# Pacing of the indirect row gathers in the three edge passes (GpSimd queue, `on_the_way` and `gathers`)

A Trainium2 kernel in raw Bass, reviewed for correctness before it was run.

## The reference

~~~python
import numpy as np
import jax
import jax.numpy as jnp
def _softmax(x, axis=-1):
    return jax.nn.softmax(x, axis=axis)
def _gelu(x):
    return jax.nn.gelu(x, approximate=True)
def _silu(x):
    return jax.nn.silu(x)
def _sigmoid(x):
    return jax.nn.sigmoid(x)
def _layernorm(x, axis=-1, eps=1e-05):
    m = jnp.mean(x, axis=axis, keepdims=True)
    v = jnp.var(x, axis=axis, keepdims=True)
    return (x - m) / jnp.sqrt(v + eps)
def _scatter_add(tgt, idx, src, axis=0):
    return tgt.at[idx].add(src)
def _segment_sum(src, seg, n):
    return jax.ops.segment_sum(src, seg, n)
kernel_name = 'mk_gnn_resnorm_d4_gnn_r8_adf535'
def setup_inputs(seed: int=0):
    np.random.seed(seed)
    _w = jnp.asarray
    def _rec_inputs():
        import jax
        import jax.numpy as jnp
        _gk = jax.random.key(seed)
        x = -0.000202 + 1 * jax.random.normal(jax.random.fold_in(_gk, 1), (12500, 64), jnp.float32)
        src = jax.random.randint(jax.random.fold_in(_gk, 2), (400000,), 0, 12500, jnp.int32)
        dst = jnp.minimum((12500 * jax.random.uniform(jax.random.fold_in(_gk, 3), (400000,)) ** 2.0).astype(jnp.int32), 99999)
        _o = jnp.argsort(dst, stable=True)
        src = src[_o]
        dst = dst[_o]
        edge_attr_64 = 0.000189758 + 1.00013 * jax.random.normal(jax.random.fold_in(_gk, 13), (400000, 64), jnp.float32)
        edge_type_8 = jax.random.randint(jax.random.fold_in(_gk, 15), (400000,), 0, 8, jnp.int32)
        node_type_4 = jax.random.randint(jax.random.fold_in(_gk, 16), (12500,), 0, 4, jnp.int32)
        return (x, src, dst, edge_attr_64, edge_type_8, node_type_4)
    x, src, dst, edge_attr_64, edge_type_8, node_type_4 = _rec_inputs()
    def _L0_gnn_setup():
        import jax, jax.numpy as jnp
        import numpy as np
        N_NODES = 12500
        N_EDGES = 200000
        IN_CH = 64
        OUT_CH = 64
        key = jax.random.key(seed)
        ks = jax.random.split(key, 6)
        x = jax.random.normal(ks[0], (N_NODES, IN_CH), dtype=jnp.float32)
        edge_index = jax.random.randint(ks[1], (2, N_EDGES), 0, N_NODES, dtype=jnp.int64)
        W1 = jax.random.normal(ks[2], (2 * IN_CH, OUT_CH), dtype=jnp.float32) * (1.0 / np.sqrt(2 * IN_CH))
        b1 = jnp.zeros((OUT_CH,), dtype=jnp.float32)
        W2 = jax.random.normal(ks[3], (OUT_CH, OUT_CH), dtype=jnp.float32) * (1.0 / np.sqrt(OUT_CH))
        b2 = jnp.zeros((OUT_CH,), dtype=jnp.float32)
        return {'x': x, 'edge_index': edge_index, 'W1': W1, 'b1': b1, 'W2': W2, 'b2': b2}
    _L0_gnn_all = _L0_gnn_setup()
    _L0_gnn_in = {k: v for k, v in _L0_gnn_all.items() if k in ('W1', 'b1', 'W2', 'b2')}
    del _L0_gnn_all
    def _L1_gnn_setup():
        import jax, jax.numpy as jnp
        import numpy as np
        N_NODES = 6250
        N_EDGES = 100000
        N_GRAPHS = 128
        D = 64
        key = jax.random.key(seed)
        ks = jax.random.split(key, 8)
        x = jax.random.normal(ks[0], (N_NODES, D), dtype=jnp.float32)
        edge_index = jax.random.randint(ks[1], (2, N_EDGES), 0, N_NODES, dtype=jnp.int64)
        edge_attr = jax.random.normal(ks[2], (N_EDGES, D), dtype=jnp.float32)
        u = jax.random.normal(ks[3], (N_GRAPHS, D), dtype=jnp.float32)
        batch = jnp.sort(jax.random.randint(ks[4], (N_NODES,), 0, N_GRAPHS, dtype=jnp.int64))
        W1 = jax.random.normal(ks[5], (3 * D, D), dtype=jnp.float32) * (1.0 / np.sqrt(3 * D))
        b1 = jnp.zeros((D,), dtype=jnp.float32)
        W2 = jax.random.normal(ks[6], (D, D), dtype=jnp.float32) * (1.0 / np.sqrt(D))
        b2 = jnp.zeros((D,), dtype=jnp.float32)
        return {'x': x, 'edge_index': edge_index, 'edge_attr': edge_attr, 'u': u, 'batch': batch, 'W1': W1, 'b1': b1, 'W2': W2, 'b2': b2}
    _L1_gnn_all = _L1_gnn_setup()
    _L1_gnn_in = {k: v for k, v in _L1_gnn_all.items() if k in ('u', 'W1', 'b1', 'W2', 'b2')}
    del _L1_gnn_all
    def _L2_gnn_setup():
        import jax, jax.numpy as jnp
        import numpy as np
        N_NODES = 12500
        N_EDGES = 125000
        D_IN = 64
        D_OUT = 64
        GROUPS = 3
        key = jax.random.key(seed)
        ks = jax.random.split(key, 7)
        feature = jax.random.normal(ks[0], (N_NODES, D_IN), dtype=jnp.float32)
        src = jax.random.randint(ks[1], (N_EDGES,), 0, N_NODES)
        dst = jax.random.randint(ks[2], (N_EDGES,), 0, N_NODES)
        W_gc = jax.random.normal(ks[3], (D_IN, GROUPS), dtype=jnp.float32)
        b_gc = jax.random.normal(ks[4], (1, GROUPS), dtype=jnp.float32)
        W_lin = jax.random.normal(ks[5], (D_OUT, D_IN), dtype=jnp.float32) * (1.0 / np.sqrt(D_IN))
        b_lin = jax.random.normal(ks[6], (D_OUT,), dtype=jnp.float32) * 0.01
        return {'feature': feature, 'src': src, 'dst': dst, 'W_gc': W_gc, 'b_gc': b_gc, 'W_lin': W_lin, 'b_lin': b_lin}
    _L2_gnn_all = _L2_gnn_setup()
    _L2_gnn_in = {k: v for k, v in _L2_gnn_all.items() if k in ('W_gc', 'b_gc', 'W_lin', 'b_lin')}
    del _L2_gnn_all
    def _L3_gnn_setup():
        import jax, jax.numpy as jnp
        import numpy as np
        N, E = (5000, 80000)
        IN, H, HS = (64, 4, 16)
        NT, ET = (4, 8)
        def typed_linear(x, W, types):
            out = jnp.zeros((x.shape[0], W.shape[-1]), x.dtype)
            for t in range(W.shape[0]):
                out = out + jnp.where((types == t)[:, None], x @ W[t], 0.0)
            return out
        def typed_head_linear(z, W, types):
            out = jnp.zeros_like(z)
            for t in range(W.shape[1]):
                out = out + jnp.where((types == t)[:, None, None], jnp.einsum('ehd,hdo->eho', z, W[:, t]), 0.0)
            return out
        key = jax.random.key(seed)
        ks = jax.random.split(key, 12)
        x = jax.random.normal(ks[0], (N, IN), jnp.float32)
        ntype = jax.random.randint(ks[1], (N,), 0, NT)
        etype = jax.random.randint(ks[2], (E,), 0, ET)
        src = jax.random.randint(ks[3], (E,), 0, N)
        dst = jax.random.randint(ks[4], (E,), 0, N)
        s_in = 1.0 / np.sqrt(IN).astype(np.float32)
        s_hs = 1.0 / np.sqrt(HS).astype(np.float32)
        s_m = 1.0 / np.sqrt(H * HS).astype(np.float32)
        Wk = jax.random.normal(ks[5], (NT, IN, H * HS), jnp.float32) * s_in
        Wq = jax.random.normal(ks[6], (NT, IN, H * HS), jnp.float32) * s_in
        Wv = jax.random.normal(ks[7], (NT, IN, H * HS), jnp.float32) * s_in
        Wa = jax.random.normal(ks[8], (NT, H * HS, H * HS), jnp.float32) * s_m
        rel_att = jax.random.normal(ks[9], (H, ET, HS, HS), jnp.float32) * s_hs
        rel_msg = jax.random.normal(ks[10], (H, ET, HS, HS), jnp.float32) * s_hs
        rel_pri = jnp.ones((H, ET), jnp.float32)
        return {'x': x, 'ntype': ntype, 'etype': etype, 'src': src, 'dst': dst, 'Wk': Wk, 'Wq': Wq, 'Wv': Wv, 'Wa': Wa, 'rel_att': rel_att, 'rel_msg': rel_msg, 'rel_pri': rel_pri}
    _L3_gnn_all = _L3_gnn_setup()
    _L3_gnn_in = {k: v for k, v in _L3_gnn_all.items() if k in ('Wk', 'Wq', 'Wv', 'Wa', 'rel_att', 'rel_msg', 'rel_pri')}
    del _L3_gnn_all
    return {'x': x, 'src': src, 'dst': dst, 'edge_attr_64': edge_attr_64, 'edge_type_8': edge_type_8, 'node_type_4': node_type_4, 'L0_gnn_W1': _L0_gnn_in['W1'], 'L0_gnn_b1': _L0_gnn_in['b1'], 'L0_gnn_W2': _L0_gnn_in['W2'], 'L0_gnn_b2': _L0_gnn_in['b2'], 'L1_gnn_u': _L1_gnn_in['u'], 'L1_gnn_W1': _L1_gnn_in['W1'], 'L1_gnn_b1': _L1_gnn_in['b1'], 'L1_gnn_W2': _L1_gnn_in['W2'], 'L1_gnn_b2': _L1_gnn_in['b2'], 'L2_gnn_W_gc': _L2_gnn_in['W_gc'], 'L2_gnn_b_gc': _L2_gnn_in['b_gc'], 'L2_gnn_W_lin': _L2_gnn_in['W_lin'], 'L2_gnn_b_lin': _L2_gnn_in['b_lin'], 'L3_gnn_Wk': _L3_gnn_in['Wk'], 'L3_gnn_Wq': _L3_gnn_in['Wq'], 'L3_gnn_Wv': _L3_gnn_in['Wv'], 'L3_gnn_Wa': _L3_gnn_in['Wa'], 'L3_gnn_rel_att': _L3_gnn_in['rel_att'], 'L3_gnn_rel_msg': _L3_gnn_in['rel_msg'], 'L3_gnn_rel_pri': _L3_gnn_in['rel_pri']}
def reference(x, src, dst, edge_attr_64, edge_type_8, node_type_4, L0_gnn_W1, L0_gnn_b1, L0_gnn_W2, L0_gnn_b2, L1_gnn_u, L1_gnn_W1, L1_gnn_b1, L1_gnn_W2, L1_gnn_b2, L2_gnn_W_gc, L2_gnn_b_gc, L2_gnn_W_lin, L2_gnn_b_lin, L3_gnn_Wk, L3_gnn_Wq, L3_gnn_Wv, L3_gnn_Wa, L3_gnn_rel_att, L3_gnn_rel_msg, L3_gnn_rel_pri):
    import jax
    import jax.numpy as jnp
    def _L0_gnn_ref(x, edge_index, W1, b1, W2, b2):
        import jax, jax.numpy as jnp
        import numpy as np
        N_NODES = 12500
        N_EDGES = 200000
        IN_CH = 64
        OUT_CH = 64
        src = edge_index[0]
        dst = edge_index[1]
        x_i = x[dst]
        x_j = x[src]
        edge_features = jnp.concatenate([x_i, x_j - x_i], axis=-1)
        h = jax.nn.relu(edge_features @ W1 + b1)
        edge_messages = h @ W2 + b2
        out = jax.ops.segment_max(edge_messages, dst, num_segments=x.shape[0])
        return jnp.where(jnp.isfinite(out), out, jnp.zeros_like(out))
    def _L1_gnn_ref(x, edge_index, edge_attr, u, batch, W1, b1, W2, b2):
        import jax, jax.numpy as jnp
        import numpy as np
        N_NODES = 6250
        N_EDGES = 100000
        N_GRAPHS = 128
        D = 64
        n_nodes = x.shape[0]
        src = edge_index[0]
        sums = jax.ops.segment_sum(edge_attr, src, num_segments=n_nodes)
        cnt = jax.ops.segment_sum(jnp.ones((edge_attr.shape[0],), edge_attr.dtype), src, num_segments=n_nodes)
        v_e = sums / jnp.maximum(cnt, 1.0)[:, None]
        comb = jnp.concatenate([x, v_e, u[batch]], axis=1)
        h = jax.nn.relu(comb @ W1 + b1)
        out = jax.nn.relu(h @ W2 + b2)
        return out
    def _L2_gnn_ref(feature, src, dst, W_gc, b_gc, W_lin, b_lin):
        import jax, jax.numpy as jnp
        import numpy as np
        N_NODES = 12500
        N_EDGES = 125000
        D_IN = 64
        D_OUT = 64
        GROUPS = 3
        N = feature.shape[0]
        msg_sum = jax.ops.segment_sum(feature[src], dst, num_segments=N)
        deg = jax.ops.segment_sum(jnp.ones_like(src, dtype=feature.dtype), dst, num_segments=N)
        h = jnp.where(deg[:, None] > 0, msg_sum / jnp.maximum(deg, 1.0)[:, None], 0.0)
        ge = jax.nn.relu(h @ W_gc + b_gc)
        top = jnp.max(ge, axis=-1, keepdims=True)
        mask = (ge == top).astype(h.dtype)
        h = h * jnp.sum(mask, axis=-1, keepdims=True)
        return h @ W_lin.T + b_lin
    def _L3_gnn_ref(x, ntype, etype, src, dst, Wk, Wq, Wv, Wa, rel_att, rel_msg, rel_pri):
        import jax, jax.numpy as jnp
        import numpy as np
        N, E = (5000, 80000)
        IN, H, HS = (64, 4, 16)
        NT, ET = (4, 8)
        def typed_linear(x, W, types):
            out = jnp.zeros((x.shape[0], W.shape[-1]), x.dtype)
            for t in range(W.shape[0]):
                out = out + jnp.where((types == t)[:, None], x @ W[t], 0.0)
            return out
        def typed_head_linear(z, W, types):
            out = jnp.zeros_like(z)
            for t in range(W.shape[1]):
                out = out + jnp.where((types == t)[:, None, None], jnp.einsum('ehd,hdo->eho', z, W[:, t]), 0.0)
            return out
        n = x.shape[0]
        h_heads, hs = (rel_att.shape[0], rel_att.shape[-1])
        sqrt_d = jnp.asarray(np.sqrt(hs), x.dtype)
        k = typed_linear(x, Wk, ntype).reshape(n, h_heads, hs)
        q = typed_linear(x, Wq, ntype).reshape(n, h_heads, hs)
        v = typed_linear(x, Wv, ntype).reshape(n, h_heads, hs)
        ke, qe, ve = (k[src], q[dst], v[src])
        kw = typed_head_linear(ke, rel_att, etype)
        qw = typed_head_linear(qe, rel_att, etype)
        a = (kw * qw).sum(-1) * rel_pri[:, etype].T / sqrt_d
        m = typed_head_linear(ve, rel_msg, etype)
        amax = jax.ops.segment_max(a, dst, num_segments=n)
        ex = jnp.exp(a - amax[dst])
        denom = jax.ops.segment_sum(ex, dst, num_segments=n)
        alpha = ex / denom[dst]
        h = jax.ops.segment_sum(m * alpha[:, :, None], dst, num_segments=n)
        h = h.reshape(n, h_heads * hs)
        return typed_linear(h, Wa, ntype)
    edge_index = jnp.stack([src, dst])
    batch0 = jnp.zeros((12500,), jnp.int32)
    x = _layernorm(x + _L0_gnn_ref(x, edge_index, L0_gnn_W1, L0_gnn_b1, L0_gnn_W2, L0_gnn_b2), axis=-1)
    x = _layernorm(x + _L1_gnn_ref(x, edge_index, edge_attr_64, L1_gnn_u, batch0, L1_gnn_W1, L1_gnn_b1, L1_gnn_W2, L1_gnn_b2), axis=-1)
    x = _layernorm(x + _L2_gnn_ref(x, src, dst, L2_gnn_W_gc, L2_gnn_b_gc, L2_gnn_W_lin, L2_gnn_b_lin), axis=-1)
    x = _layernorm(x + _L3_gnn_ref(x, node_type_4, edge_type_8, src, dst, L3_gnn_Wk, L3_gnn_Wq, L3_gnn_Wv, L3_gnn_Wa, L3_gnn_rel_att, L3_gnn_rel_msg, L3_gnn_rel_pri), axis=-1)
    return x
_drawn_inputs = setup_inputs
def setup_inputs(seed=0):
    import zlib
    import numpy as np
    out = dict(_drawn_inputs(seed))
    spreads = {'L0_gnn_b1': (0.0, 0.1),
     'L0_gnn_b2': (0.0, 0.1),
     'L1_gnn_b1': (0.0, 0.1),
     'L1_gnn_b2': (0.0, 0.1),
     'L3_gnn_rel_pri': (1.0, 0.2)}
    factors = {'L2_gnn_W_gc': 8.0, 'L2_gnn_b_lin': 4.533}
    for name, (base, spread) in spreads.items():
        noise = np.random.default_rng([zlib.crc32(name.encode()), seed]).standard_normal(out[name].shape)
        drawn = base * np.exp(spread * noise) if base else spread * noise
        out[name] = jnp.asarray(drawn.astype(out[name].dtype))
    for name, factor in factors.items():
        out[name] = (out[name] * factor).astype(out[name].dtype)
    return out
~~~

## The kernel before

This version passed the check below.

Parts that the change does not touch are left out, as marked.

~~~python
from contextlib import ExitStack
import concourse.bass as bass
from concourse import mybir
P = 128
SUB = 5
KS = 5
COLS = SUB * KS
F = 64
NB = 7
H, HD, ET, NTY = 4, 16, 8, 4
HR = HD + 1
ROW3 = H * (HR + 1)
AGW = F + 1
LN_EPS = 1e-5
FAR = 1.0e30
SKIP = 1.0e6
F32 = mybir.dt.float32
BF16 = mybir.dt.bfloat16
I32 = mybir.dt.int32
U8 = mybir.dt.uint8
ALU = mybir.AluOpType
ACT = mybir.ActivationFunctionType
AX = mybir.AxisListType.X
# ... lines 24 to 36 left out
def gnn_program(nc, x, src, dst, attr, etype, ntype, w, out):
    N, E = x.shape[0], src.shape[0]
    J = E // P
    CL = J // SUB
    T = J // COLS
    NG = T * KS
    NC = P * SUB
    NT = -(-N // P)
    NP = NT * P
    NBAT = NT // NB
    LAST = N - (NT - 1) * P
    assert E == P * SUB * CL and T * KS == CL and T % 2 == 1 and NT % NB == 0 and NBAT % 2 == 0 and NBAT >= 4
    AGR = NP + P
    def scratch(name, shape, dt=F32):
        return nc.dram_tensor(name, shape, dt, kind="Internal").ap()
# ... lines 52 to 68 left out
    with ExitStack() as ctx, ExitStack() as ctx_a, ExitStack() as ctx_e, ExitStack() as ctx_l:
        def sb(name, shape, dt=F32, stack=ctx):
            return stack.enter_context(nc.sbuf_tensor(name, shape, dt))
        def sem(name):
            return ctx.enter_context(nc.semaphore(name))
        pair = [ctx.enter_context(nc.psum_tensor(f"pair{i}", [P, 1024], F32)) for i in range(2)]
        bank = [ctx.enter_context(nc.psum_tensor(f"bank{i}", [P, 512], F32)) for i in range(4)]
# ... lines 76 to 125 left out
        A = ctx_a
# ... lines 127 to 140 left out
        L = ctx_l
# ... lines 142 to 175 left out
        EDG = ctx_e
# ... lines 177 to 218 left out
        d_t1, d_q, d_pr, d_ar, d_mp, d_m, d_dm, d_ex, d_wm, d_ta, d_acc, d_st = [
            sem("d_" + n) for n in ("keep", "side", "prod", "score", "open", "max", "diff", "exp", "wmsg",
                                    "decay", "acc", "staged")]
        g_in = [[sem(f"gat_in{i}{k}") for k in range(KS)] for i in range(2)]
        gi_st = sem("gi_staged")
        e_in = {c: [sem(f"{c}_side_in{i}") for i in range(2)] for c in "bd"}
# ... lines 225 to 241 left out
        ZR = 9
        AFL = AGR // P * AGW
        AGG_Z = 16 * SUB * -(-AFL // (COLS * F))
# ... lines 245 to 248 left out
        EDGES = {"b": 0, "c": 1, "d": 2}
        def landed(c, t, tp, less=0):
            return t * (8 * SUB) + ((16 if tp == 0 else 8) * SUB + EDGES[c] * turns(tp) * 16 * SUB - less)
        def gslot(c, tp, k):
# ... lines 253 to 258 left out
            return nc.Fori(*bounds, engines=(eng.engine,), hint_back_edge=True)
        def each_iteration(eng, body):
            body(0, 0, True)
            with loop(eng, 1, T - 1, 2) as t:
                body(t, 1, False)
                body(t + 1, 0, False)
        wide = lambda v: v.rearrange("(a n) -> a n", a=1).partition_broadcast(P).rearrange("p a n -> p (a n)")
        col = lambda v: v.rearrange("(n a) -> n a", a=1)
        W1, W2 = w["L0_gnn_W1"], w["L0_gnn_W2"]
        loads = [
            (w_ab[:, 0, :], W1[0:F, :]), (w_ab[:, 1, :], W1[F:2 * F, :]),
            (w2_0[0:F, 0, :], W2), (w2_0[F:P, 1, :], W2),
            (b1_0[:], wide(w["L0_gnn_b1"])), (b2_0[:], wide(w["L0_gnn_b2"])),
            (w1_1[:], w["L1_gnn_W1"][0:2 * F, :]), (w1u_1[:], w["L1_gnn_W1"][2 * F:3 * F, :]),
            (u_col[:], col(w["L1_gnn_u"][0])), (b1_1[:], col(w["L1_gnn_b1"])),
            (w2_1[:], w["L1_gnn_W2"]), (b2_1[:], wide(w["L1_gnn_b2"])),
            (w_2[:, 0:F], w["L2_W_lin_T"]), (w_2[:, F:F + 3], w["L2_gnn_W_gc"]),
            (bgc[:], wide(w["L2_gnn_b_gc"][0])), (blin[:], wide(w["L2_gnn_b_lin"])),
        ]
        for ty in range(NTY):
            for i, n in enumerate(("k", "v", "q")):
                loads.append((w_kvq[ty % 2 * F:ty % 2 * F + F, ty // 2, i * F:(i + 1) * F], w[f"L3_gnn_W{n}"][ty]))
            loads.append((w_a3[:, ty, :], w["L3_gnn_Wa"][ty]))
        for h in range(H):
            hs = slice(h * HD, (h + 1) * HD)
            loads.append((rat[hs, :, hs], w["L3_rel_att_T"][h]))
            loads.append((w_rel[F + h * HD:F + (h + 1) * HD, :, F + h * HD:F + (h + 1) * HD],
                          w["L3_gnn_rel_msg"][h].rearrange("e d o -> d e o")))
        loads.append((pri[:], w["L3_gnn_rel_pri"].rearrange("(a h) e -> a h e", a=1).partition_broadcast(F)
                      .rearrange("p a h e -> p (a h) e")))
        W_IN = 16 * len(loads)
        block = ctx.enter_context(nc.Block())
        @block.sync
        def _(sp):
            ids = lambda v: v.rearrange("(p s i) -> p s i", p=P, s=SUB)
            sp.dma_start(dst_i[:], ids(dst)).then_inc(ids_in, 16)
            sp.wait_ge(zeroed, ZR)
            sp.dma_start(src_i[:, :, 0:CL], ids(src)).then_inc(ids_in, 16)
            sp.dma_start(t_idx[:, :, 0:CL], ids(etype)).then_inc(ids_in, 16)
            sp.dma_start(x_sb[:, 0:NT - 1, :], node_tiles(x[0:N - LAST, :])).then_inc(x_in, 16)
            sp.dma_start(x_sb[0:LAST, NT - 1, :], x[N - LAST:N, :]).then_inc(x_in, 16)
            with nc.allow_non_contiguous_dma("small index rows"):
                sp.dma_start(nt_i[:, 0:NT - 1], ntype[0:N - LAST].rearrange("(t p) -> p t", p=P)).then_inc(x_in, 16)
                sp.dma_start(nt_i[0:LAST, NT - 1:NT], ntype[N - LAST:N].rearrange("(p a) -> p a", a=1)).then_inc(x_in, 16)
                dv = dst.rearrange("(q i) -> q i", i=CL)
                sp.dma_start(joins_i[0:1, 0, :], dv[:, 0:1].rearrange("q a -> a q")).then_inc(oob_in, 16)
                sp.dma_start(joins_i[0:1, 1, :], dv[:, CL - 1:CL].rearrange("q a -> a q")).then_inc(oob_in, 16)
            with nc.allow_non_contiguous_dma("weights"):
                for d, s in loads:
                    sp.dma_start(d, s).then_inc(w_in, 16)
            for r in range(SUB):
                flat = agg_d[r].rearrange("(p a) f -> p (a f)", p=P)
                for o in range(0, flat.shape[1], COLS * F):
                    n = min(COLS * F, flat.shape[1] - o)
                    sp.dma_start(flat[:, o:o + n], zeros[:, 0:n]).then_inc(agg_z, 16)
            with loop(sp, 0, NBAT - 1, 2) as b:
                for i in range(2):
                    sp.wait_ge(l_b, b + (i + 1))
                    sp.dma_start(node_tiles(tab_b)[:, bass.ds((b + i) * NB, NB), :], bst[i][:]).then_inc(l_out[i], 16)
            sp.wait_ge(l_a, NBAT + 1)
            sp.dma_start(node_tiles(tab_a), side[:]).then_inc(l_ao, 16)
            def load_attr(t, tp, first):
                if not first:
                    sp.wait_ge(a_red, t * KS - KS + 1)
                sp.dma_start(at[tp][:].rearrange("p s k f -> p s (k f)"),
                             chains(attr)[:, :, bass.ds(t * (KS * F), KS * F)]).then_inc(a_ld[tp], 16)
            each_iteration(sp, load_attr)
            def first_out(n):
                sp.wait_ge(fr, 16 * SUB * (n + 1))
                sp.dma_start(chains(starts_d)[:, :, 0:F], first_rows[:]).then_inc(fr_w, 16)
                sp.wait_ge(fr_w, 16 * (n + 1))
            sp.wait_ge(scat, 16 * NT)
            first_out(0)
            def edge_io(c, side_done, run_done, run_d, width, with_side):
                def load(t, tp):
                    sp.dma_start(edge0[tp][:].rearrange("p s k f -> p s (k f)"),
                                 chains(starts_d)[:, :, bass.ds(t * (KS * F), KS * F)]).then_inc(e_in[c][tp], 16)
                def store(t, tp):
                    sp.dma_start(chains(run_d)[:, :, bass.ds(t * (KS * width), KS * width)],
                                 run_view(tp, width).rearrange("p s k f -> p s (k f)")).then_inc(r_out[c][tp], 16)
                def body(t, tp):
                    if with_side:
                        sp.wait_ge(side_done, t * KS)
                        load(t + 1, 1 - tp)
                    sp.wait_ge(run_done, t * KS)
                    store(t - 1, 1 - tp)
                if with_side:
                    load(0, 0)
                    load(1, 1)
                with loop(sp, 1, T - 3, 2) as t:
                    body(t, 1)
                    body(t + 1, 0)
                body(T - 2, 1)
                sp.wait_ge(run_done, (T - 1) * KS)
                store(T - 2, 1)
                sp.wait_ge(run_done, T * KS)
                store(T - 1, 0)
                for tp in range(2):
                    sp.wait_ge(r_out[c][tp], 16 + 16 * turns(tp))
            def carry_out(n, car, width):
                sp.wait_ge(k_row, n + 1)
                sp.dma_start(car[0:NC, :].rearrange("(c p) f -> p c f", p=P), full[:, :, 0:width]).then_inc(k_out, 16)
                sp.dma_start(car[NC:NC + 1, :], neutral[0:1, 0:width]).then_inc(k_out, 16)
            edge_io("b", b_a, b_s, run0, F, True)
            carry_out(0, car0, F)
            def agg_in(b, bp):
                for r in range(SUB):
                    sp.dma_start(ac[bp][:, r, :, :], node_tiles(agg_d[r][0:NP, :])[:, bass.ds(b * NB, NB), :]
                                 ).then_inc(n_ac[bp], 16)
            def table_out(c, b, table):
                sp.wait_ge(n_use[c], b + 1)
                sp.dma_start(node_tiles(table)[:, bass.ds(b * NB, NB), :], x_sb[:, bass.ds(b * NB, NB), :]
                             ).then_inc(n_out[c], 16)
            for r in range(SUB):
                sp.wait_ge(a_sc[r], 16 * NG)
            agg_in(0, 0)
            agg_in(1, 1)
            with loop(sp, 0, NBAT - 3, 2) as b:
                for i in range(2):
                    table_out("1", b + i, tab_x2)
                    agg_in(b + i + 2, i)
            for b in range(NBAT - 2, NBAT):
                table_out("1", b, tab_x2)
            edge_io("c", None, c_s, run2, F, False)
            carry_out(1, car2, F)
            t_rows = tab_t.rearrange("(t p e) f -> p t (e f)", p=P, e=ET)
            with loop(sp, 0, NT - 1, 2) as n:
                for i in range(2):
                    sp.wait_ge(ta3, n * 2 + (2 * i + 4))
                    sp.dma_start(t_rows[:, bass.ds(n + i, 1), :], trow[i][:].rearrange("p e f -> p (e f)").unsqueeze(1)
                                 ).then_inc(t_o[i], 16)
            sp.wait_ge(tq, NT)
            sp.dma_start(node_tiles(tab_q), side[:]).then_inc(n_out["2"], 16)
            sp.wait_ge(scat, 2 * 16 * NT)
            first_out(1)
            edge_io("d", d_q, d_acc, run3, ROW3, True)
            carry_out(2, car3, ROW3)
            sp.wait_ge(n_use["3"], NBAT)
            sp.dma_start(node_tiles(out[0:N - LAST, :]), x_sb[:, 0:NT - 1, :]).then_inc(o_out, 16)
            sp.dma_start(out[N - LAST:N, :], x_sb[0:LAST, NT - 1, :]).then_inc(o_out, 16)
            sp.wait_ge(o_out, 32)
        @block.gpsimd
        def _(pool):
            pool.memset(ident[:], 0.0).then_inc(cst_p, 1)
            pool.memset(upper[:], 1.0).then_inc(cst_p, 1)
            pool.iota(iota_i[:], [[1, P]], base=0, channel_multiplier=0).then_inc(cst_p, 1)
            pool.iota(spare_i[:], [[0, 1]], base=NP, channel_multiplier=1).then_inc(cst_p, 1)
            pool.wait_ge(cst_p, 4)
            pool.affine_select(out=ident[:], in_=ident[:], compare_op=ALU.not_equal, fill=1.0, base=0,
                               pattern=[[-1, P]], channel_multiplier=1).then_inc(cst_p, 1)
            pool.affine_select(out=upper[:], in_=upper[:], compare_op=ALU.is_ge, fill=0.0, base=-1,
                               pattern=[[1, P]], channel_multiplier=-1).then_inc(cst_p, 1)
            pool.wait_ge(agg_z, AGG_Z)
            def scatter_add(t, tp, first):
                for k in range(KS):
                    n = t * KS + k
                    pool.wait_ge(a_row, n + 1)
                    pool.nop(nofuse=True)
                    pool.wait_ge(a_idx, n + 1)
                    pool.nop(nofuse=True)
                    for r in range(SUB):
                        if not (first and k == 0):
                            pool.wait_ge(a_sc[r], n * 16)
                            pool.nop(nofuse=True)
                        pool.indirect_dma_start(
                            agg_d[r], rows(agg_d[r], ag_idx[:, k, r:r + 1]), sums[:, k, r, :], None,
                            bounds_check=AGR - 1, oob_is_err=True, compute_op=ALU.add).then_inc(a_sc[r], 16)
            each_iteration(pool, scatter_add)
            def to_starts(n, table, table_ready, ready):
                pool.wait_ge(table_ready, ready)
                pool.wait_ge(a_done, 1)
                pool.wait_ge(e0_z, 16 * T)
                if n:
                    pool.wait_ge(fr_w, 16)
                    for tp in range(2):
                        pool.wait_ge(e_in["b"][tp], 16 * turns(tp))
                for i in range(SUB):
                    pool.indirect_dma_start(first_rows[:, i, :], None, table, rows(table, first_i[:, i:i + 1])
                                            ).then_inc(fr, 16)
                for t in range(NT):
                    pool.indirect_dma_start(starts_d, rows(starts_d, start_x[:, t:t + 1]), side[:, t, :], None,
                                            bounds_check=E - 1, oob_is_err=False).then_inc(scat, 16)
            to_starts(0, tab_a, l_ao, 16)
            for i in range(2):
                pool.wait_ge(l_out[i], 16 + 8 * NBAT)
            def on_the_way(c, t, tp, k):
                if k >= 2:
                    pool.wait_ge(g_in[tp][k - 2], landed(c, t, tp))
                else:
                    pool.wait_ge(g_in[1 - tp][KS + k - 2], landed(c, t, 1 - tp, 8 * SUB))
                pool.nop(nofuse=True)
            def gathers(c, table, used):
                def body(t, tp, first):
                    opening = first and tp == 0
                    pool.wait_ge(gi_st, t + (EDGES[c] * (T + 2) + 1))
                    pool.nop(nofuse=True)
                    for k in range(KS):
                        if not first:
                            pool.wait_ge(used, t * KS + (k - 2 * KS + 1))
                            pool.nop(nofuse=True)
                        out_rows = gslot(c, tp, k)
                        if not (opening and k < 2):
                            on_the_way(c, t, tp, k)
                        for s in range(SUB):
                            pool.indirect_dma_start(out_rows[:, s, :], None, table,
                                                    rows(table, gi[tp][:, s, k:k + 1])).then_inc(g_in[tp][k], 16)
                body(0, 0, True)
                body(1, 1, True)
                with loop(pool, 2, T - 1, 2) as t:
                    body(t, 0, False)
                    body(t + 1, 1, False)
                body(T - 1, 0, False)
            def node_rows(c, run_d, car, width, n):
                def batch(b, bp):
                    pool.wait_ge(n_st[c], b * 2 + 2)
                    pool.nop(nofuse=True)
                    for i in range(NB):
                        pool.indirect_dma_start(r1[bp][:, i, 0:width], None, run_d,
                                                rows(run_d, est[bp][:, i:i + 1])).then_inc(n_r[c][bp], 16)
                        pool.indirect_dma_start(r2[bp][:, i, 0:width], None, car,
                                                rows(car, cst[bp][:, i:i + 1])).then_inc(n_r[c][bp], 16)
                tag = {"1": "b", "2": "c", "3": "d"}[c]
                for tp in range(2):
                    pool.wait_ge(r_out[tag][tp], 16 + 16 * turns(tp))
                pool.wait_ge(k_out, 32 * (n + 1))
                batch(0, 0)
                batch(1, 1)
                with loop(pool, 2, NBAT - 1, 2) as b:
                    for i in range(2):
                        pool.wait_ge(n_use[c], b + (i - 1))
                        pool.nop(nofuse=True)
                        batch(b + i, i)
            gathers("b", tab_b, b_u)
            node_rows("1", run0, car0, F, 0)
            pool.wait_ge(n_out["1"], 16 * NBAT)
            gathers("c", tab_x2, c_s)
            node_rows("2", run2, car2, F, 1)
            to_starts(1, tab_q, n_out["2"], 16)
            for i in range(2):
                pool.wait_ge(t_o[i], 16 + 8 * NT)
            pool.wait_ge(scat, 2 * 16 * NT)
            gathers("d", tab_t, d_wm)
            node_rows("3", run3, car3, ROW3, 2)
        @block.scalar
        def _(act):
            act.wait_ge(zeroed, ZR)
            act.wait_ge(x_in, 64)
            def stage_x(b):
                act.activation(xst[:], x_sb[:, bass.ds(b * NB, NB), :], ACT.Copy).then_inc(l_st, 1)
            stage_x(0)
            with loop(act, 0, NBAT - 1, 2) as b0:
                for i in range(2):
                    b = b0 + i
                    act.wait_ge(l_tr, b + 1)
                    stage_x(b + 1)
                    act.activation(xTs[i][:, 0:4, :], pair[0][0:F, 0:512].rearrange("p (c n) -> p c n", c=4),
                                   ACT.Copy).then_inc(l_ev, 1)
                    act.activation(xTs[i][:, 4:NB, :], pair[0][0:F, 512:512 + (NB - 4) * P]
                                   .rearrange("p (c n) -> p c n", n=P), ACT.Copy).then_inc(l_ev, 1)
                    act.wait_ge(l_mm, b + 1)
                    act.wait_ge(l_out[i], b * 8 + (16 if i == 0 else 8))
                    act.activation(bst[i][:], pair[1][:, 0:NB * P].rearrange("p (c n) -> p c n", n=P)[:, :, F:2 * F],
                                   ACT.Copy).then_inc(l_b, 1)
            def stage_a(t, tp):
                cs = bass.ds(t * KS, KS)
                act.activation(st_hi[tp][:], s_hi[:, :, cs], ACT.Copy, scale=float(P)).then_inc(a_st, 1)
                act.activation(st_lo[tp][:], s_lo[:, :, cs], ACT.Copy).then_inc(a_st, 1)
                act.activation(st_dh[tp][:], d_hi[:, :, cs], ACT.Copy).then_inc(a_st, 1)
                act.activation(st_dl[tp][:], d_lo[:, :, cs], ACT.Copy).then_inc(a_st, 1)
                act.activation(st_s[tp][:], src_i[:, :, cs], ACT.Copy).then_inc(a_st, 1)
                act.activation(st_d[tp][:], src_i[:, :, cs], ACT.Identity, bias=spare[:, 0:1], scale=-1.0
                               ).then_inc(a_st, 1)
            act.wait_ge(prep, 1)
            stage_a(0, 0)
            def phase_a(t, tp, first):
                act.dma_start(starts_d.rearrange("(p j) f -> p (j f)", p=P)[:, bass.ds(t * (COLS * F), COLS * F)],
                              zeros[:]).then_inc(e0_z, 16)
                for k in range(KS):
                    n = t * KS + k
                    act.wait_ge(a_eq, n + 1)
                    if not (first and k < 2):
                        act.wait_ge(a_red, n - 1)
                    act.activation(same_bf[(tp + k) % 2][:], same[(tp + k) % 2][:], ACT.Copy).then_inc(a_sb, 1)
                    act.wait_ge(a_red, n + 1)
                    if not first:
                        for r in range(SUB):
                            act.wait_ge(a_sc[r], n * 16 - 16 * (KS - 1))
                    act.activation(sums[:, k, :, :],
                                   bank[(tp + k) % 2][:, 0:SUB * AGW].rearrange("p (c f) -> p c f", c=SUB),
                                   ACT.Copy).then_inc(a_row, 1)
                    if k == 2:
                        if not first:
                            act.wait_ge(a_idx, t * KS)
                        stage_a(t + 1, 1 - tp)
            each_iteration(act, phase_a)
            def stage_index(index, t, tp):
                act.activation(gi[tp][:], index[:, :, bass.ds(t * KS, KS)], ACT.Copy).then_inc(gi_st, 1)
            def stage(st, t, tp, with_pen):
                cs = bass.ds(t * KS, KS)
                act.activation(ct[tp][:], cont[:, :, cs], ACT.Copy).then_inc(st, 1)
                if with_pen:
                    act.activation(pn[tp][:], cont[:, :, cs], ACT.Copy, bias=-FAR, scale=FAR).then_inc(st, 1)
            act.wait_ge(a_done, 1)
            stage_index(src_i, 0, 0)
            stage_index(src_i, 1, 1)
            stage(b_st, 0, 0, True)
            def phase_b(t, tp, first):
                for k in range(KS):
                    n = t * KS + k
                    act.wait_ge(b_tr, n + 1)
                    if not (first and k < 2):
                        act.wait_ge(b_msg, n - 1)
                    q = (tp + k) % 2
                    act.activation(hT[q][:, 0:2, :], bank[q][:, 0:256].rearrange("p (c n) -> p c n", c=2),
                                   ACT.Relu).then_inc(b_h, 1)
                    act.activation(hT[q][0:F, 2, :], bank[q][0:F, 256:384], ACT.Relu).then_inc(b_h, 1)
                    if k == 2:
                        if not first:
                            act.wait_ge(b_s, t * KS)
                        stage(b_st, t + 1, 1 - tp, True)
                stage_index(src_i, t + 2, tp)
            each_iteration(act, phase_b)
            def stage_nodes(c, b, bp):
                act.activation(est[bp][:], end_x[:, bass.ds(b * NB, NB)], ACT.Copy).then_inc(n_st[c], 1)
                act.activation(cst[bp][:], car_x[:, bass.ds(b * NB, NB)], ACT.Copy).then_inc(n_st[c], 1)
            def root(c, b, i):
                act.wait_ge(n_s[c], b)
                act.activation(sm[:, 2, :], sm[:, 1, :], ACT.Sqrt, bias=eps_c[:, 0:1], scale=1.0 / F
                               ).then_inc(n_a2[c], 1)
            def node_loop(c, body):
                stage_nodes(c, 0, 0)
                stage_nodes(c, 1, 1)
                with loop(act, 0, NBAT - 1, 2) as b:
                    for i in range(2):
                        body(b + i)
                        act.wait_ge(n_r[c][i], b * (16 * NB) + 32 * NB)
                        stage_nodes(c, b + (i + 2), i)
            def stage1(b):
                root("1", b * 2 + 1, 0)
                act.wait_ge(n_m["1"], b * 3 + 1)
                act.activation(cT[:, 0:4, :], pair[0][:, 0:512].rearrange("p (c n) -> p c n", c=4),
                               ACT.Copy).then_inc(n_a2["1"], 1)
                act.activation(cT[:, 4:NB, :], pair[0][:, 512:NB * P].rearrange("p (c n) -> p c n", n=P),
                               ACT.Copy).then_inc(n_a2["1"], 1)
                act.wait_ge(n_m["1"], b * 3 + 2)
                act.activation(hTn[:, 0:4, :], pair[1][0:F, 0:512].rearrange("p (c n) -> p c n", c=4),
                               ACT.Relu, bias=c_1[:, 0:1]).then_inc(n_a2["1"], 1)
                act.activation(hTn[:, 4:NB, :], pair[1][0:F, 512:NB * P].rearrange("p (c n) -> p c n", n=P),
                               ACT.Relu, bias=c_1[:, 0:1]).then_inc(n_a2["1"], 1)
                root("1", b * 2 + 2, 1)
            node_loop("1", stage1)
            act.wait_ge(n_use["1"], NBAT)
            stage_index(src_i, 0, 0)
            stage_index(src_i, 1, 1)
            stage(c_st, 0, 0, False)
            def phase_c(t, tp, first):
                if not first:
                    act.wait_ge(c_s, t * KS)
                stage(c_st, t + 1, 1 - tp, False)
                act.wait_ge(c_s, t * KS + KS)
                stage_index(src_i, t + 2, tp)
            each_iteration(act, phase_c)
            def stage2(b):
                act.wait_ge(n_m["2"], b * 2 + 1)
                act.activation(cT[0:F, 0:4, :], pair[0][0:F, 0:512].rearrange("p (c n) -> p c n", c=4),
                               ACT.Copy).then_inc(n_a2["2"], 1)
                act.activation(cT[0:F, 4:NB, :], pair[0][0:F, 512:NB * P].rearrange("p (c n) -> p c n", n=P),
                               ACT.Copy).then_inc(n_a2["2"], 1)
                root("2", b + 1, 0)
            node_loop("2", stage2)
            def evac_xm(n, i):
                act.wait_ge(tp1, n + 1)
                act.activation(xmT[i][:], bank[i][:, 0:2 * P].rearrange("p (a n) -> p a n", a=2), ACT.Copy
                               ).then_inc(ta1, 1)
            def evac_kv(n, i):
                act.wait_ge(tp2, n + 1)
                act.activation(kvT[i][:], pair[0][:, 0:P], ACT.Copy).then_inc(ta2, 1)
            evac_xm(0, 0)
            evac_kv(0, 0)
            with loop(act, 0, NT - 1, 2) as n:
                for i in range(2):
                    evac_xm(n + (i + 1), 1 - i)
                    evac_kv(n + (i + 1), 1 - i)
                    act.wait_ge(tp4, n + (i + 1))
                    act.wait_ge(t_o[i], n * 8 + 16)
                    for hb in range(2):
                        act.activation(trow[i][:, 4 * hb:4 * hb + 4, :],
                                       pair[1][:, 512 * hb:512 * hb + 512].rearrange("p (e f) -> p e f", e=4),
                                       ACT.Copy).then_inc(ta3, 1)
            stage_index(t_idx, 0, 0)
            stage_index(t_idx, 1, 1)
            stage(d_st, 0, 0, True)
            def phase_d(t, tp, first):
                for k in range(KS):
                    n = t * KS + k
                    q = (tp + k) % 2
                    act.wait_ge(d_dm, n * 2 + 2)
                    if not (first and k < 2):
                        act.wait_ge(d_acc, n - 1)
                    act.activation(al[q][:], dm[q][:, 0, :, :], ACT.Exp).then_inc(d_ex, 1)
# ... lines 659 to 678 left out
        def _(pe):
# ... lines 680 to 712 left out
            def rank_rows(t, tp, k, first):
                q = (tp + k) % 2
                n = t * KS + k
                if not (first and k < 2):
                    pe.wait_ge(a_eq, n - 1)
                for s in range(SUB):
# ... lines 719 to 745 left out
            def phase_a(t, tp, first):
                pe.wait_ge(a_st, t * 6 + 6)
                for k in range(KS):
                    rank_rows(t, tp, k, first)
                    if k:
                        reduce_cols(t, tp, k - 1, first and k - 1 < 2, first and k == 1)
                reduce_cols(t, tp, KS - 1, False, False)
            each_iteration(pe, phase_a)
# ... lines 754 to 783 left out
            def phase_b(t, tp, first):
                for k in range(KS):
                    rows_T(t, tp, k, first and k < 2)
                    if k:
                        messages(t, tp, k - 1, first and k - 1 < 2)
                    elif not first:
                        messages(t - 1, 1 - tp, KS - 1, False)
# ... lines 791 to 866 left out
        def _(v):
            TT = v.tensor_tensor
            TS = v.tensor_scalar
# ... lines 870 to 940 left out
            def compare(t, tp, k, first):
                q = (tp + k) % 2
                n = t * KS + k
                early = first and k < 2
                v.wait_ge(a_bc, n + 1)
                if not early:
# ... lines 947 to 955 left out
            def table_rows(t, tp, k, first):
                n = t * KS + k
                q = (tp + k) % 2
                v.wait_ge(a_red, n + 1)
                if not (first and k == 0):
                    v.wait_ge(a_idx, n)
                v.scalar_tensor_tensor(ag_t[:], bank[3][:, 0:SUB], 1.0, st_d[tp][:, :, k], ALU.min,
# ... lines 963 to 979 left out
            W = lambda i: nwork[:, i, :]
# ... lines 981 to 1023 left out
            def phase_b(t, tp, first):
                v.wait_ge(b_st, t * 2 + 2)
                v.wait_ge(e_in["b"][tp], sides(t, tp))
                for k in range(KS):
                    n = t * KS + k
                    back = (t, tp, k - 2) if k >= 2 else None if first else (t - 1, 1 - tp, k + KS - 2)
                    was_first = first and k == 2
                    if not (first and k == 0):
                        v.wait_ge(b_a, n)
                    TT(t1[:], cur[:], spread(ct[tp][:, :, k], F), ALU.mult).then_inc(b_t1, 1)
# ... lines 1034 to 1037 left out
                    v.wait_ge(b_t1, n + 1)
                    if not (first and k == 0):
                        v.wait_ge(b_u, n)
                    TT(cur[:], t1[:], edge0[tp][:, :, k, :], ALU.add).then_inc(b_a, 1)
                    if back:
                        run_max(*back)
                    v.wait_ge(g_in[tp][k], landed("b", t, tp))
                    v.wait_ge(b_a, n + 1)
                    if not (first and k < 2):
                        v.wait_ge(b_tr, n - 1)
                    TT(ub[(tp + k) % 2][:], cur[:], gslot("b", tp, k), ALU.add).then_inc(b_u, 1)
# ... lines 1049 to 1137 left out
            def phase_c(t, tp, first):
                v.wait_ge(c_st, t + 1)
                v.wait_ge(r_out["c"][tp], sides(t, tp))
                for k in range(KS):
                    n = t * KS + k
                    if not (first and k == 0):
                        v.wait_ge(c_s, n)
                    TT(p1[:], previous(tp, k, F, first), spread(ct[tp][:, :, k], F), ALU.mult).then_inc(c_t1, 1)
                    v.wait_ge(c_t1, n + 1)
                    v.wait_ge(g_in[tp][k], landed("c", t, tp))
                    TT(run_view(tp, F)[:, :, k, :], p1[:], gslot("c", tp, k), ALU.add).then_inc(c_s, 1)
            each_iteration(v, phase_c)
# ... lines 1150 to 1192 left out
            def decay(t, tp, k, first):
                n, q = t * KS + k, (tp + k) % 2
                if not (first and k == 0):
                    v.wait_ge(d_acc, n)
                TT(ta[:], before3(tp, k, first)[:, :, :, 0:HR], spread(al[q][:], HR), ALU.mult).then_inc(d_ta, 1)
# ... lines 1198 to 1202 left out
            def phase_d(t, tp, first):
# ... lines 1204 to 1206 left out
                for k in range(KS):
                    n, q = t * KS + k, (tp + k) % 2
                    back = (t, tp, k - 1) if k else None if first else (t - 1, 1 - tp, KS - 1)
                    if not (first and k == 0):
                        v.wait_ge(d_q, n)
                    TT(t1[:], cur[:], spread(ct[tp][:, :, k], F), ALU.mult).then_inc(d_t1, 1)
                    if back:
                        weigh(*back)
                    v.wait_ge(d_t1, n + 1)
                    if not (first and k == 0):
                        v.wait_ge(d_pr, n)
                        v.wait_ge(d_ar, n)
                    TT(cur[:], t1[:], edge0[tp][:, :, k, :], ALU.add).then_inc(d_q, 1)
                    if back:
                        decay(*back, first and k == 1)
                    v.wait_ge(d_q, n + 1)
                    v.wait_ge(g_in[tp][k], landed("d", t, tp))
                    TT(pr[:], gslot("d", tp, k)[:, :, 0:F], cur[:], ALU.mult).then_inc(d_pr, 1)
                    if back:
                        accumulate(*back)
                    v.wait_ge(d_pr, n + 1)
                    if not (first and k == 0):
                        v.wait_ge(d_dm, n * 2)
                    v.tensor_reduce(ar[:], pr[:].rearrange("p s (h d) -> p s h d", h=H), AX, ALU.add
# ... lines 1231 to 1237 left out
                    v.wait_ge(d_m, n + 1)
                    if not (first and k < 2):
                        v.wait_ge(d_ex, n * 2 - 2)
                    TT(dm[q][:, 0], mp[:], mx, ALU.subtract).then_inc(d_dm, 1)
# ... lines 1242 to 1277 left out
_INS = ["x", "src", "dst", "edge_attr_64", "edge_type_8", "node_type_4"]
_WEIGHTS = ["L0_gnn_W1", "L0_gnn_b1", "L0_gnn_W2", "L0_gnn_b2", "L1_gnn_u", "L1_gnn_W1", "L1_gnn_b1",
            "L1_gnn_W2", "L1_gnn_b2", "L2_gnn_W_gc", "L2_gnn_b_gc", "L2_gnn_b_lin", "L3_gnn_Wk", "L3_gnn_Wq",
            "L3_gnn_Wv", "L3_gnn_Wa", "L3_gnn_rel_msg", "L3_gnn_rel_pri"]
def kernel(**inputs):
# ... lines 1283 to 1291 left out
    for name, a in laid.items():
        arrays[f"in_{name}"] = a
        aps[name] = nc.dram_tensor(f"in_{name}", a.shape, _mybir.dt.from_np(a.dtype), kind="ExternalInput").ap()
    shape = laid["x"].shape
    out = nc.dram_tensor("out_0", shape, _mybir.dt.float32, kind="ExternalOutput").ap()
# ... lines 1297 to 1300 left out
~~~

## The change

The edge passes fetch table rows with five indirect gathers per column step, and `on_the_way` limits how many may be outstanding on the GpSimd queue. The change makes that limit finer. Instead of holding a whole step until the step two before it has landed, each gather `s` of step `k` waits until the previous step's count has advanced by `s + 1` gathers. About one step's worth of gathers then stays in flight, refilled one gather at a time.

~~~diff
--- before.py
+++ after.py
@@ -440,13 +440,14 @@
                                             bounds_check=E - 1, oob_is_err=False).then_inc(scat, 16)
             to_starts(0, tab_a, l_ao, 16)
             for i in range(2):
                 pool.wait_ge(l_out[i], 16 + 8 * NBAT)
-            def on_the_way(c, t, tp, k):
-                if k >= 2:
-                    pool.wait_ge(g_in[tp][k - 2], landed(c, t, tp))
+            def on_the_way(c, t, tp, k, s):
+                left = 16 * (SUB - 1 - s)
+                if k:
+                    pool.wait_ge(g_in[tp][k - 1], landed(c, t, tp, left))
                 else:
-                    pool.wait_ge(g_in[1 - tp][KS + k - 2], landed(c, t, 1 - tp, 8 * SUB))
+                    pool.wait_ge(g_in[1 - tp][KS - 1], landed(c, t, 1 - tp, left + 8 * SUB))
                 pool.nop(nofuse=True)
             def gathers(c, table, used):
                 def body(t, tp, first):
                     opening = first and tp == 0
@@ -456,11 +457,11 @@
                         if not first:
                             pool.wait_ge(used, t * KS + (k - 2 * KS + 1))
                             pool.nop(nofuse=True)
                         out_rows = gslot(c, tp, k)
-                        if not (opening and k < 2):
-                            on_the_way(c, t, tp, k)
                         for s in range(SUB):
+                            if not (opening and k == 0):
+                                on_the_way(c, t, tp, k, s)
                             pool.indirect_dma_start(out_rows[:, s, :], None, table,
                                                     rows(table, gi[tp][:, s, k:k + 1])).then_inc(g_in[tp][k], 16)
                 body(0, 0, True)
                 body(1, 1, True)
~~~

## The check

The check is the build for the chip, then a run in the instruction-level simulator with its race detector on. The run must end, and the outputs must be finite and agree with the reference within bounds. The ways it can end:

A. it passes
B. a data race: two accesses to the same memory (SBUF, PSUM or DRAM) that nothing orders, a PSUM bank conflict among them
C. a semaphore race: a wait that different increments can meet, or an increment or clear that is not ordered with a wait and can change what the wait sees
D. deadlock or hang: instructions wait on each other for ever, whether the build finds the cycle, the simulator stops, or the run times out
E. NaN or inf turns up in an output or on the way
F. wrong values: finite, but they differ from the reference by more than the check allows
G. a read of memory that was never written or still holds another tile's data, or an access out of bounds
H. the build refuses the kernel: no space, an operand or instruction that the hardware rules do not allow, or a check of the builder such as low-precision accumulation
I. the chip stops the program with an error

## The review, before the run

**What the wait protects.** `on_the_way` only paces the queue. The gathered rows are consumed on the Vector engine behind `v.wait_ge(g_in[tp][k], landed("b", t, tp))`, which is the full count and is unchanged; passes "c" and "d" do the same. Slot reuse is held by `pool.wait_ge(used, t * KS + (k - 2 * KS + 1))`, also unchanged.

**Index tiles.** `gi[tp]` is filled by `stage_index` behind `gi_st`. In pass "b" it is restaged only after the `b_tr` waits for all five steps, which lie behind the Vector engine's full `g_in` waits. The throttle was not what protected it. Safe.

**Arithmetic of the thresholds.** With `SUB = 5`, `landed("b", 0, 0)` is 80. For `k >= 1` the waits on `g_in[tp][k-1]` are 80 - 64 = 16, then 32, 48, 64, 80.
- For `k == 0`, `t = 1`: `landed(c, 1, 0, left + 40)` = 40 + 80 - 40 - left = 80 - left, which is t = 0's last step.
- For `t = 2`, `tp = 0`: 80 + 40 - 40 - left = 80 - left on `g_in[1][4]`, which is t = 1's last step.
- Passes "c" and "d" add `turns` of the same parity that is indexed.

Every threshold is reachable from gathers already issued on this queue.

**Deadlock.** Each new wait depends only on DMAs issued earlier in the same program. The opening step skips it with `opening and k == 0`. No cycle is formed.

**Who increments the semaphore.** This place deserves the least trust. All five gathers of a step end in `.then_inc(g_in[tp][k], 16)`, on one semaphore. Take pass "b", t = 0. Step 0 issues s = 0..4 with no wait between them, so five DMAs are in flight, each adding 16 to `g_in[0][0]`. Step 1, s = 0 then waits for `g_in[0][0] >= 16`.

Nothing makes gather 0's sixteen increments arrive first. Gather 1 or gather 3 can supply them, or a mixture of engine completions from several gathers can. The waits at 32, 48 and 64 have the same defect. Only 80 has a single meaning.

Later steps do not repair this. Gather (k-1, 1) waits on a count of step k-2, never on gather (k-1, 0), so gathers of one step still overlap.

The Trainium skill's page "DMA: Bandwidth & Descriptors" says that an intermediate value does not tell which bytes have landed. It also says DMAs on one queue are not ordered in completion and that in-flight slots need a semaphore each.

**How the rest of the kernel treats this.** Shown waits on DMA counters use totals of everything issued so far, or chained increments.
- `g_in` is split by `[tp][k]`, and `l_out`, `r_out`, `t_o` and `n_r` by parity.
- `a_sc[r]` is shared across steps, but each scatter first waits `a_sc[r], n * 16`, so its increments are in order.
- The old `on_the_way` also waited for whole steps.

The new partial waits break this discipline. A checker that requires a wait to be met by a determined set of increments should reject the first one it meets, even though no data depends on which gather arrived.

**Values, memory, build.** Tables, offsets, destinations and arithmetic are untouched, so if the run ended the values would match. There are more waits and nops on the GpSimd stream (25 per body instead of 5), each with a short-lived loop expression. Register pressure is a slight risk only.

**Way out for a pass.** It passes if the detector treats gathers on one GpSimd queue as finishing in order. The splitting of `g_in` and `n_r`, both incremented from that queue, argues against this.

Chances: A 13%, B 2%, C 80%, D 2%, E 0.5%, F 0.5%, G 0.5%, H 1%, I 0.5%.

Forecast: C

## The result

The version failed with a semaphore race.

~~~text
SemaphoreRace: Pool (I-1290) waits for semaphore $170 gat_in00 >= 16, which can be met by Pool (I-1276) (incremented it to 16) and also by Pool (I-1288) (incremented it to 80): on hardware the wait may pass after either.
~~~

## The repair

A later version passed the same check. Against the failing version:

~~~diff
--- before.py
+++ after.py
@@ -435,38 +435,37 @@
                 for i in range(SUB):
                     pool.indirect_dma_start(first_rows[:, i, :], None, table, rows(table, first_i[:, i:i + 1])
                                             ).then_inc(fr, 16)
                 for t in range(NT):
                     pool.indirect_dma_start(starts_d, rows(starts_d, start_x[:, t:t + 1]), side[:, t, :], None,
                                             bounds_check=E - 1, oob_is_err=False).then_inc(scat, 16)
             to_starts(0, tab_a, l_ao, 16)
             for i in range(2):
                 pool.wait_ge(l_out[i], 16 + 8 * NBAT)
-            def on_the_way(c, t, tp, k, s):
-                left = 16 * (SUB - 1 - s)
+            def on_the_way(c, t, tp, k):
                 if k:
-                    pool.wait_ge(g_in[tp][k - 1], landed(c, t, tp, left))
+                    pool.wait_ge(g_in[tp][k - 1], landed(c, t, tp))
                 else:
-                    pool.wait_ge(g_in[1 - tp][KS - 1], landed(c, t, 1 - tp, left + 8 * SUB))
+                    pool.wait_ge(g_in[1 - tp][KS - 1], landed(c, t, 1 - tp, 8 * SUB))
                 pool.nop(nofuse=True)
             def gathers(c, table, used):
                 def body(t, tp, first):
                     opening = first and tp == 0
                     pool.wait_ge(gi_st, t + (EDGES[c] * (T + 2) + 1))
                     pool.nop(nofuse=True)
                     for k in range(KS):
                         if not first:
                             pool.wait_ge(used, t * KS + (k - 2 * KS + 1))
                             pool.nop(nofuse=True)
                         out_rows = gslot(c, tp, k)
                         for s in range(SUB):
-                            if not (opening and k == 0):
-                                on_the_way(c, t, tp, k, s)
+                            if s == 3 and not (opening and k == 0):
+                                on_the_way(c, t, tp, k)
                             pool.indirect_dma_start(out_rows[:, s, :], None, table,
                                                     rows(table, gi[tp][:, s, k:k + 1])).then_inc(g_in[tp][k], 16)
                 body(0, 0, True)
                 body(1, 1, True)
                 with loop(pool, 2, T - 1, 2) as t:
                     body(t, 0, False)
                     body(t + 1, 1, False)
                 body(T - 1, 0, False)
             def node_rows(c, run_d, car, width, n):
~~~

## Why

**The fault.** The five gathers of one column step share one semaphore:

`rows(table, gi[tp][:, s, k:k + 1])).then_inc(g_in[tp][k], 16)`

Before the change, `on_the_way` waited once per step, for a full step's count. The change calls it before each gather and subtracts a remainder: `left = 16 * (SUB - 1 - s)`, then `pool.wait_ge(g_in[tp][k - 1], landed(c, t, tp, left))`. With `SUB = 5`, `left` is 64, 48, 32, 16, 0, so four of the five waits ask for only part of a step.

**How the message arises.** `gat_in00` is `g_in[0][0]`, by its name `gat_in{i}{k}`. Pool waits on it only from step `k = 1` with `tp = 0`. In pass "b" at `t = 0`, `landed("b", 0, 0, 64)` is 0 + 80 - 64 = 16. Later trips and passes ask for more, so a wait for `>= 16` is the one in front of the first gather of step 1 in `body(0, 0, True)`.

The semaphore counts 16, 32, 48, 64, 80 over step 0. The reported increment to 16 belongs to the first of the five gathers and the increment to 80 to the fifth.

The opening step skips `on_the_way` (`not (opening and k == 0)`), so all five are issued with no completion wait between them. Any of them may finish first and lift the count to 16. The wait can therefore be met by I-1276 or by I-1288, which is what the tool states.

The waits at 32, 48 and 64 have the same form, as do those in the `else` branch for `s` from 0 to 3. The run stopped at the first, so those are not run.

**The repair.** The lines that remove the fault drop `left` and the `s` argument:
- `pool.wait_ge(g_in[tp][k - 1], landed(c, t, tp))`
- `pool.wait_ge(g_in[1 - tp][KS - 1], landed(c, t, 1 - tp, 8 * SUB))`

Each now asks for the total issued so far on that semaphore: 80 on the first turn, 160 on the second, with the earlier passes added by `landed`. That total needs every gather of the step. The next increments of the same semaphore come in a later body on the same queue (two bodies later within a pass), after this wait. The value then has one meaning, so this is a cure of the ambiguous wait and not a hidden one.

`if s == 3 and ...` is pacing. It lets three gathers of step `k` go out before the whole of step `k - 1` must have landed, so at most eight are outstanding. The kernel before the change allowed ten. Placing the wait at `s == 0` with full counts should clear the race as well (not run).

Slot reuse (`used`), index staging (`gi_st`) and the Vector engine's waits have no part in the fault and are unchanged. The repair keeps the failing version's skip for the opening step.

**Not settled.** One run covers both edits of the repair together, so the placement at `s == 3` was not tested apart. The kernel before the change supports full counts being enough, since it waited on them and passed.

## On a chip

No wrong data is to be expected, because the Vector engine still reads each slot behind the full count, `v.wait_ge(g_in[tp][k], landed("b", t, tp))`, and the partial waits only pace the Pool queue. What is lost is the meaning of the pacing: by the Trainium skill's page "DMA: Bandwidth & Descriptors" a DMA's sixteen engines finish independently, so a count of 64 can leave all five gathers unfinished, which together with four new ones is still fewer than the ten the earlier version allowed. This rests on the lines of code shown and that page; no run on a chip is shown.

## The review in hindsight

The review was right, and named the very wait that the tool reported: "Step 1, s = 0 then waits for `g_in[0][0] >= 16`."

The deciding step was to leave the arithmetic, which was sound and reachable, and ask who supplies the count: "Nothing makes gather 0's sixteen increments arrive first." It then checked whether a later wait chained the gathers of one step, and found that "Gather (k-1, 1) waits on a count of step k-2, never on gather (k-1, 0)".

The comparison with `a_sc[r]` was the useful control. That semaphore is also shared and also waited on at values below its final total, but each scatter first waits for the one before it, so its increments come in order.

The review also separated the pacing from the data, which kept it from B and F. The counter-case it left open, gathers on one queue taken as finishing in order, was ruled out by the run. There is no flaw that touches the result.

## What to carry to other kernels

When several DMAs increment one semaphore and nothing orders their completions, wait only for the total of all that can have been issued on it by the time the wait passes; a partial value does not say which of them finished. Check this whenever a change makes a throttle finer: compute each threshold and ask whether one set of increments alone can reach it. A wait that only paces a queue is judged by the same rule as one that guards data. For a finer grain, chain the increments as the `a_sc[r]` scatters do, or move a full-count wait to a later point of the issue loop, as the repair does.
